# A change to a kernel

A Trainium2 kernel in raw Bass. Each change is traced through the code before it is run; then its result is given, and at the end why.

## The inputs

From the reference program:

~~~python
kernel_name = 'mk_gnn_resnorm_d4_gnn_r32_5e44c4'
~~~

The reference program's inputs, by name, type and shape:

~~~text
x: float32 [50000, 64]
src: int32 [50000]
dst: int32 [50000]
edge_attr_16: float32 [50000, 16]
edge_attr_64: float32 [50000, 64]
edge_type_3: int32 [50000]
edge_weight: float32 [50000]
node_type_2: int32 [50000]
L0_gnn_We1: float32 [192, 128]
L0_gnn_be1: float32 [128]
L0_gnn_We2: float32 [128, 64]
L0_gnn_be2: float32 [64]
L0_gnn_Wn1: float32 [192, 128]
L0_gnn_bn1: float32 [128]
L0_gnn_Wn2: float32 [128, 64]
L0_gnn_bn2: float32 [64]
L1_gnn_W: float32 [64, 64]
L1_gnn_b: float32 [64]
L2_gnn_W1: float32 [2, 64, 64]
L2_gnn_b1: float32 [2, 64]
L2_gnn_W2: float32 [2, 64, 64]
L2_gnn_b2: float32 [2, 64]
L2_gnn_W3: float32 [2, 64, 64]
L2_gnn_b3: float32 [2, 64]
L2_gnn_W4: float32 [2, 64, 64]
L2_gnn_b4: float32 [2, 64]
L2_gnn_W5: float32 [3, 16, 64]
L2_gnn_b5: float32 [3, 64]
L3_gnn_W: float32 [64, 192]
L3_gnn_b: float32 [64]
~~~

## The kernel

This version passes the check below. Parts that the changes do not touch are left out, as marked.

~~~python
import math
from contextlib import ExitStack, contextmanager
import concourse.bass as bass
from concourse import mybir
P = 128
N = 50000
D = 64
HID = 128
F_EDGE = 16
NODE_TYPES = 2
EDGE_TYPES = 3
TILES = 4
GROUP = TILES * P
GROUPS = 2 * -(-N // (2 * GROUP))
WIDE = 8
WIDE_GROUPS = GROUPS * TILES // WIDE
# ... lines 17 to 24 left out
WINDOW_TILES = WIDE + 1
# ... lines 26 to 48 left out
    def __init__(self, it, k, ahead=2):
        self.it, self.k, self.ahead = it, k, ahead
        self.g, self.h, self.round = it * 2 + k, k % 2, it + k // 2
# ... lines 52 to 71 left out
        self.it, self.made, self.base = 0, 0, 0
# ... lines 73 to 79 left out
        self.it, self.base, self.made = it, self.base + self.made, 0
    def leave(self, rounds):
        assert self.made == self.per_round, self.made
        self.it, self.base, self.made = 0, self.base + rounds * self.made, 0
class Turn:
    def __init__(self, it, k, fixed):
        self.it, self.k, self.fixed = it, k, fixed
        self.g, self.h, self.round = it * 2 + k, k % 2, it + k // 2
        self.tiles = bass.ds(self.g * WIDE, WIDE)
        self.exists = not fixed or 0 <= k < WIDE_GROUPS
    def at(self, d):
        return Turn(self.it, self.k + d, self.fixed)
# ... lines 92 to 115 left out
def build(nc, io):
    with ExitStack() as whole:
# ... lines 118 to 165 left out
        numbers_all = sb("numbers_all", [P, WIDE_GROUPS, 2, WINDOW_TILES])
        index_all = sb("index_all", [P, WIDE_GROUPS, 3, WINDOW_TILES], i32)
# ... lines 168 to 208 left out
        def edge_buffers(c, tag):
# ... lines 210 to 230 left out
            hw = eb("hw", [P, TILES, 2 * D])
# ... lines 232 to 404 left out
        def compare_bands(S, numbers, tiles=range(WINDOW_TILES)):
# ... lines 406 to 609 left out
        class Norm:
# ... lines 611 to 622 left out
            def scale(self, dve, link, out, g, std, done):
# ... lines 624 to 632 left out
        def projection_biases(centred):
            with ExitStack() as c:
                s = c.enter_context(phase_semaphores(nc, f"pb{int(centred)}_", ("loaded", "link")))
                b1234, rest, top = [c.enter_context(nc.sbuf_tensor(f"pb{int(centred)}_{n}", [PART_ROWS, WIDE, 4 * D], dt))
                                    for n, dt in (("b1234", f32), ("rest", f32), ("top", bf16))]
                mean = c.enter_context(nc.sbuf_tensor(f"pb{int(centred)}_mean", [PART_ROWS, WIDE], f32))
# ... lines 639 to 657 left out
        def general():
          with ExitStack() as only:
# ... lines 660 to 671 left out
            with ExitStack() as c:
# ... lines 673 to 681 left out
                degree, kept, not_positive, safe, root, rroot, at_least_1, positive = numbers(
# ... lines 683 to 845 left out
            def edge_sums(tag, gathered_from, sums, signed):
                before, adds_before = gathers_a, adds
                with ExitStack() as c:
# ... lines 849 to 861 left out
                    def _(pool):
                        def gather(t, h, it):
# ... lines 864 to 867 left out
                            index = gidx[h] if signed else idx[h]
# ... lines 869 to 968 left out
            with ExitStack() as c:
# ... lines 970 to 979 left out
                ntype, log = numbers("ntype", "log")
# ... lines 981 to 1146 left out
                def _(dve):
# ... lines 1148 to 1151 left out
                    def kept(b):
# ... lines 1153 to 1180 left out
            def edge_attention():
                with ExitStack() as c:
# ... lines 1183 to 1236 left out
                    def _(dve):
                        FW = F_EDGE * EDGE_TYPES
                        with dve.Fori(0, STEPS, 1) as it:
                            link, end = linker(dve, s["link"], it, 20)
                            for h in range(2):
# ... lines 1242 to 1273 left out
                                score = small[1][:, TILES:2 * TILES]
                                link(nc.vector.tensor_scalar(score, small[1][:, 0:TILES], HEAD_DIM ** -0.5, None, ALU.mult))
                                link(nc.vector.tensor_reduce(small[2][:, 0:TILES], score.unsqueeze(2), AX.X, ALU.max))
                                nc.vector.tensor_tensor(small[2][:, TILES:2 * TILES], score, small[2][:, 0:TILES], ALU.subtract).then_inc(s["score"], 1)
# ... lines 1278 to 1281 left out
                                nc.vector.tensor_tensor(msg[:, :, 0:D], hw[:, :, 0:D], over_features(small[5][:, 0:TILES]), ALU.mult).then_inc(s["msg"], 1)
# ... lines 1283 to 1335 left out
            with ExitStack() as c:
# ... lines 1337 to 1342 left out
                v, x3 = rows("v"), rows("x3_", D, 2)
# ... lines 1344 to 1346 left out
                x3_psum, pair_psum = bank[0], wide_bank[1:3]
# ... lines 1348 to 1392 left out
                        pool.tensor_copy(x_all[:, b.tiles, :], x3[b.h][:]).then_inc(s["kept"], 1)
# ... lines 1394 to 1463 left out
            with ExitStack() as c:
# ... lines 1465 to 1530 left out
                def _(dve):
# ... lines 1532 to 1536 left out
                    def step(b, first, last):
# ... lines 1538 to 1548 left out
                        dve.wait_ge(stored[b.h], b.round * 16 + stored_at[b.h])
# ... lines 1550 to 1555 left out
        def per_group(cols):
            return cols.unsqueeze(2).to_broadcast([P, WIDE, D])
        def first_node_stage():
            with ExitStack() as c:
# ... lines 1560 to 1569 left out
                v, scaled, tenth = rows("v"), rows("scaled"), rows("tenth")
                degree, safe = [c.enter_context(nc.sbuf_tensor(f"f0_{n}", [P, WIDE_GROUPS * WIDE], f32)) for n in ("degree", "safe")]
                positive = c.enter_context(nc.sbuf_tensor("f0_positive", [P, WIDE_GROUPS * WIDE], f32))
# ... lines 1573 to 1610 left out
                def _(pe):
                    def transposes(b):
                        if b.at(-1).exists:
                            pe.wait_ge(s["in_T"], b.g)
                        pe.wait_ge(loaded[b.h], b.round * 64 + 64)
# ... lines 1616 to 1667 left out
                    pe.wait_ge(s["scaled"], 3)
# ... lines 1669 to 1671 left out
                def _(act):
                    def inputs(b):
# ... lines 1674 to 1677 left out
                        nc.scalar.activation(receivedT[:], received_psum[:], ACT.Copy).then_inc(s["in_T"], 1)
                    def pairs_copied(b):
# ... lines 1680 to 1682 left out
                        nc.scalar.activation(x1T[:], pair_psum[:], ACT.Copy).then_inc(s["x1_T"], 1)
# ... lines 1684 to 1686 left out
                        nc.scalar.activation(tenth[:], x1[b.h][:], ACT.Copy, scale=ALPHA).then_inc(s["tenth"], 1)
# ... lines 1688 to 1692 left out
                    def step(b):
# ... lines 1694 to 1700 left out
                        if b.exists:
                            norm.act_square(act, b.g, s["centred"], s["square"])
# ... lines 1703 to 1709 left out
                def _(pool):
                    links = Links(pool, s["pool_link"], 2 * 3, passed)
                    link = links.link
                    def double(b):
                        if b.at(-2).exists:
                            pool.wait_ge(s["centred"], b.g - 1)
                        pool.wait_ge(loaded[b.h], b.round * 64 + 64)
# ... lines 1717 to 1720 left out
                    def own_part(b):
# ... lines 1722 to 1724 left out
                        if b.at(-2).exists:
                            pool.wait_ge(stored[b.h], b.round * 32)
                        pool.sem_inc(passed, 1)
                        link(pool.tensor_tensor(scaled[:], moved[b.h][:], per_group(dis_all[:, b.tiles]), ALU.mult))
                        link(pool.tensor_tensor(scaled[:], scaled[:], b_conv[:].unsqueeze(1).to_broadcast([P, WIDE, D]), ALU.add))
                        pool.wait_ge(s["tenth"], b.g + 1)
                        pool.tensor_tensor(own[b.h][:], scaled[:], tenth[:], ALU.add).then_inc(s["own"], 1)
                    def step(b):
                        if b.k == 0 and b.fixed:
# ... lines 1734 to 1738 left out
                        if b.exists:
                            pool.wait_ge(s["x1"], b.g + 1)
                            pool.sem_inc(passed, 1)
                            pool.tensor_copy(x_all[:, b.tiles, :], x1[b.h][:]).then_inc(s["kept"], 1)
                    pool.wait_ge(s["scaled"], 3)
# ... lines 1744 to 1747 left out
                def _(dve):
# ... lines 1749 to 1761 left out
                    for half in range(2):
                        part = Wpair[half * D:(half + 1) * D, half, :]
                        dve.tensor_scalar(part, part, 1.0 - ALPHA, None, ALU.mult).then_inc(s["scaled"], 1)
                    dve.tensor_scalar(b_conv[:], b_conv[:], 1.0 - ALPHA, None, ALU.mult).then_inc(s["scaled"], 1)
# ... lines 1766 to 1771 left out
                    def moved_rows(b):
                        dve.wait_ge(s["conv"], b.g + 1)
                        if b.at(-2).exists:
                            dve.wait_ge(s["own"], b.g - 1)
                            dve.wait_ge(stored[b.h], b.round * 32)
                        nc.vector.tensor_tensor(moved[b.h][:], wide_rows(pair_psum), per_group(dis_all[:, b.tiles]), ALU.mult
                                                ).then_inc(s["moved"], 1)
                    def step(b):
# ... lines 1780 to 1786 left out
                        if b.exists:
                            norm.variance(dve, link, b.g, s["square"], s["var"])
                            if b.at(-2).exists:
                                dve.wait_ge(s["own"], b.g - 1)
                                dve.wait_ge(s["kept"], b.g - 1)
                            norm.scale(dve, link, x1[b.h][:], b.g, s["std"], s["x1"])
# ... lines 1793 to 1796 left out
        class Sums:
            def __init__(self, c, tag, s):
                def buf(name, shape, dt=f32):
                    return [c.enter_context(nc.sbuf_tensor(f"{tag}{name}{h}", shape, dt)) for h in range(2)]
                K = WINDOW_TILES
                self.s = s
                self.index, self.S = buf("index", [P, K], i32), buf("S", [P, K, 3 * P], bf16)
                self.rest, self.third = buf("rest", [P, K, D]), buf("third", [P, K, D], bf16)
                self.numbers = buf("numbers", [P, 2, K])
            def take_index(self, b, column):
                nc.vector.tensor_scalar(self.index[b.h][:], index_all[:, bass.ds(b.g, 1), column, :].rearrange("p g k -> p (g k)"),
                                        1.0, None, ALU.mult).then_inc(self.s["index"], 1)
            def dve_remainder(self, dve, b, rows):
                if b.at(-2).exists:
                    dve.wait_ge(self.s["agg"], b.g - 1)
                nc.vector.tensor_tensor(self.rest[b.h][:], rows[:], high(rows[:]), ALU.subtract).then_inc(self.s["remainder"], 1)
# ... lines 1813 to 1827 stand in the diff
                    last.then_inc(self.s["S"], 1)
            def matmuls(self, pe, b, rows, to):
                pe.wait_ge(self.s["split"], b.g + 1)
                pe.wait_ge(self.s["S"], b.g + 1)
                pe.sem_inc(pe_passed, 1)
                parts = high(rows[:]), high(self.rest[b.h][:]), self.third[b.h][:]
                sum_bands(self.S[b.h], lambda k, part: parts[part][:, k, :], lambda t: to[:, t * D:(t + 1) * D]).then_inc(self.s["agg"], 1)
        SUM_NAMES = ("index", "numbers", "S", "remainder", "split", "agg", "rows_loaded0", "rows_loaded1", "link", "sp_passed")
        def message_stage():
            with ExitStack() as c:
                s = c.enter_context(phase_semaphores(nc, "m1_", (
                    "cols_loaded", "idx", "gathered0", "gathered1", "edges_loaded0", "edges_loaded1", "x_loaded0", "x_loaded1", "dst_loaded", "feat_loaded", "src_loaded",
                    "win_loaded", "rows_loaded", "transposed", "cat_T", "r", "r_first", "r_rest", "r_second", "r_split", "across",
                    "hidden", "hidden_T", "typed", "w", "w_out", "w_stored", "out", "msg", "remainder", "split", "in_remainder", "in_split",
                    "msg_stored0", "msg_stored1", "same", "scat_idx", "sums", "rows", "sent_done0", "sent_done1",
                    "win_f", "relative", "relative_stored", "columns", "kept_columns", "numbers", "S", "ew_parts", "agg", "recv", "recv_stored",
# ... lines 1844 to 1858 left out
                K = WINDOW_TILES
# ... lines 1860 to 1886 left out
                in_third, S = buf("in_third", [P, K, D + 4], bf16), buf("S", [P, K, 3 * P], bf16)
# ... lines 1888 to 1898 left out
                def _(sp):
                    def edges_of(b):
                        return bass.ds(b.g * (WIDE * P), WIDE * P)
                    def load_x(b):
# ... lines 1903 to 1905 left out
                        start = sp.value_load(node_starts[0:1, bass.ds(b.g, 1)], min_val=0, max_val=ROWS)
                        sp.dma_start(xT[b.h], io["x_T"][:, bass.ds(start, WINDOW)]).then_inc(x_loaded[b.h], 16)
# ... lines 1908 to 1913 left out
                    def load_window(b):
# ... lines 1915 to 1919 left out
                        start = sp.value_load(starts[0:1, bass.ds(b.g * WIDE, 1)], min_val=0, max_val=ROWS)
                        for to, name in ((win_i[0:K, :], "dst_lin"), (win_i[32:32 + K, :], "src_lin"), (win_f[64:64 + K, :], "ew_lin")):
                            sp.dma_start(to, io[name][bass.ds(start, WINDOW)].rearrange("(k p) -> k p", p=P)).then_inc(s["win_loaded"], 16)
# ... lines 1923 to 1927 left out
                    def load_receivers(b):
# ... lines 1929 to 1931 left out
                        sp.dma_start(dst_row[:].rearrange("p t j -> p (t j)"), edge_dst_t[bass.ds(b.g, 1), :].to_broadcast([P, WIDE * P])).then_inc(s["dst_loaded"], 16)
# ... lines 1933 to 1938 left out
                    def load_parts(b):
                        n = b.at(1) if b.at(1).exists else b
                        sp.wait_ge(msg_stored[n.h], (n.round + 1) * 16)
                        sp.sem_inc(s["sp_passed"], 1)
                        sp.wait_ge(msg_stored[1 - n.h], (n.at(-1).round + 1) * 16)
# ... lines 1944 to 1948 left out
                        sp.dma_start(in_rows, messages_t[bass.ds(start, WINDOW), :].rearrange("(k p) d -> p k d", p=P)).then_inc(s["rows_loaded"], 16)
                    def step(b):
# ... lines 1951 to 1981 left out
                        if b.exists:
                            sp.wait_ge(s["relative"], b.g + 1)
                            sp.sem_inc(s["sp_passed"], 1)
                            sp.dma_start(dst_rows_t[bass.ds(b.g, 1), :].rearrange("g (k p) -> (g k) p", p=P), relative[:]).then_inc(s["relative_stored"], 16)
# ... lines 1986 to 2032 left out
                def _(pe):
                    def transposes(b, half):
                        if b.at(-1).exists:
                            pe.wait_ge(s["cat_T"], b.g * 2 - 1 + half)
                        if half == 0:
                            pe.wait_ge(gathered[b.h], (b.round + 1) * (16 * WIDE))
# ... lines 2039 to 2042 left out
                    def receivers(b, i):
                        if i == 0:
                            pe.wait_ge(x_loaded[b.h], (b.round + 1) * 16)
# ... lines 2046 to 2051 left out
                    def hidden(b, half):
# ... lines 2053 to 2055 left out
                        if half == 0:
                            pe.wait_ge(edges_loaded[b.h], (b.round + 1) * 16)
# ... lines 2058 to 2225 left out
                def _(dve):
# ... lines 2227 to 2279 left out
                    def take_index(b):
                        if b.at(-2).exists:
                            dve.wait_ge(gathered[b.h], b.round * (16 * WIDE))
                            dve.wait_ge(s["scat_idx"], b.g - 1)
                        nc.vector.tensor_copy(idx[b.h][:], src_cols[:, b.tiles]).then_inc(s["idx"], 1)
# ... lines 2285 to 2320 left out
                        nc.vector.tensor_tensor(msg[b.h], wide_rows(edge_psum), be2[:].unsqueeze(1).to_broadcast([P, WIDE, D]), ALU.add).then_inc(s["msg"], 1)
# ... lines 2322 to 2342 left out
                    def window_rows(b):
# ... lines 2344 to 2349 left out
                        nc.vector.tensor_tensor(relative[:], win_f[0:K, :], row_base[:, bass.ds(b.g, 1)].to_broadcast([K, P]), ALU.subtract).then_inc(s["relative"], 1)
                    def keep_columns(b):
# ... lines 2352 to 2359 left out
                        nc.vector.scalar_tensor_tensor(of_group(index_all, 1), src, 2.0, negative[:], ALU.mult, ALU.add).then_inc(s["kept_columns"], 1)
                    def bands(b):
                        if b.at(-1).exists:
                            dve.wait_ge(s["agg"], b.g * 2)
                        nc.vector.tensor_scalar(numbers[:], numbers_all[:, bass.ds(b.g, 1), :, :].rearrange("p g n k -> p (g n) k"),
                                                1.0, None, ALU.mult).then_inc(s["numbers"], 1)
                        dve.wait_ge(s["numbers"], b.g + 1)
                        link(nc.vector.tensor_copy(ew_parts[:, :, 0], numbers[:, 1, :]))
                        link(nc.vector.tensor_tensor(ew_rest[:], numbers[:, 1, :], ew_parts[:, :, 0], ALU.subtract))
                        link(nc.vector.tensor_copy(ew_parts[:, :, 1], ew_rest[:]))
                        nc.vector.tensor_tensor(ew_parts[:, :, 2], ew_rest[:], ew_parts[:, :, 1], ALU.subtract).then_inc(s["ew_parts"], 1)
                        compare_bands(S, numbers).then_inc(s["S"], 1)
# ... lines 2372 to 2406 left out
        def convolution():
            with ExitStack() as c:
# ... lines 2409 to 2411 left out
                rows_loaded, own_loaded, types_loaded, h_stored = [[s[f"{n}{h}"] for h in range(2)] for n in (
                    "rows_loaded", "own_loaded", "types_loaded", "h_stored")]
                rows, numbers = wide_buffers(c, "f1_")
                K = WINDOW_TILES
# ... lines 2416 to 2419 left out
                o, neg, exped, v, centred, square = [rows(n) for n in ("o", "neg", "exped", "v", "centred", "square")]
                total, mean, sum_sq, log, rstd, rstd_1, rstd_0 = numbers("total", "mean", "sum_sq", "log", "rstd", "rstd_1", "rstd_0")
# ... lines 2422 to 2428 left out
                def _(sp):
# ... lines 2430 to 2434 left out
                    def load_types(b):
# ... lines 2436 to 2438 left out
                        sp.dma_start(types[b.h][:], io["ntype_rows"][:, bass.ds(b.g * P, P)]).then_inc(types_loaded[b.h], 16)
# ... lines 2440 to 2458 left out
                def _(pool):
                    def step(b):
                        if not b.exists:
                            return
                        pool.wait_ge(s["index"], b.g + 1)
# ... lines 2464 to 2466 left out
                        for k in range(K):
                            pool.indirect_dma_start(in_rows[b.h][:, k, :], None, y1_t,
                                                    bass.IndirectOffsetOnAxis(ap=sums.index[b.h][:, k:k + 1], axis=0)
                                                    ).then_inc(rows_loaded[b.h], 16)
# ... lines 2471 to 2506 left out
                def _(act):
                    act.preload_act_table_set("natural_log_exp_and_others")
                    def exponential(b):
                        act.wait_ge(s["o"], b.g + 1)
                        nc.scalar.activation(neg[:], o[:], ACT.Relu, scale=-1.0).then_inc(s["neg"], 1)
                        act.wait_ge(s["neg"], b.g + 1)
                        nc.scalar.activation(exped[:], neg[:], ACT.Exp, scale=-1.0).then_inc(s["exp"], 1)
                    def pair_copied(b, pair):
# ... lines 2515 to 2518 left out
                        nc.scalar.activation(h_out[:, 2 * pair:2 * pair + 2, :], out[:, :, 0:3 * D], ACT.Copy)
                        nc.scalar.activation(x_all[:, bass.ds(b.g * WIDE + 2 * pair, 2), :], out[:, :, 3 * D:4 * D], ACT.Copy).then_inc(s["h"], 1)
                    def root(b):
                        act.wait_ge(s["sum_sq"], b.g + 1)
                        nc.scalar.activation(log[:], sum_sq[:], ACT.Ln, bias=ln_eps[:, 0:1], scale=1.0 / D).then_inc(s["log"], 1)
                        act.wait_ge(s["log"], b.g + 1)
                        nc.scalar.activation(rstd[:], log[:], ACT.Exp, scale=-0.5).then_inc(s["rstd"], 1)
                    def squared(b):
                        act.wait_ge(s["centred"], b.g + 1)
                        nc.scalar.activation(square[:], centred[:], ACT.Square).then_inc(s["square"], 1)
                    def typed_copied(b):
# ... lines 2530 to 2532 left out
                        nc.scalar.activation(typedT[:], typed_psum[:], ACT.Copy).then_inc(s["typed_T"], 1)
# ... lines 2534 to 2552 left out
                def _(dve):
                    links = Links(dve, s["link"], 2 * 6)
                    link = links.link
                    def weigh(b):
                        if b.at(-2).exists:
                            dve.wait_ge(s["agg"], b.g - 1)
                        dve.wait_ge(rows_loaded[b.h], (b.round + 1) * 16 * K)
                        weights = numbers_all[:, bass.ds(b.g, 1), 1, :].rearrange("p g k -> p (g k)")
                        nc.vector.tensor_tensor(weighed[b.h][:], in_rows[b.h][:], weights.unsqueeze(2).to_broadcast([P, K, D]), ALU.mult).then_inc(s["weighed"], 1)
                    def convolved(b):
                        dve.wait_ge(s["agg"], b.g + 1)
                        dve.wait_ge(own_loaded[b.h], (b.round + 1) * 16)
                        link(nc.vector.tensor_tensor(o[:], wide_rows(agg_psum[b.h]), per_group(dis_all[:, b.tiles]), ALU.mult))
                        nc.vector.tensor_tensor(o[:], o[:], own[b.h][:], ALU.add).then_inc(s["o"], 1)
                    def centre(b):
                        dve.wait_ge(s["o"], b.g + 1)
                        dve.wait_ge(s["exp"], b.g + 1)
# ... lines 2570 to 2572 left out
                        nc.vector.scalar_tensor_tensor(centred[:], per_group(total[:]), -1.0 / D, v[:], ALU.mult, ALU.add).then_inc(s["centred"], 1)
                    def compare_types(b):
                        if b.at(-2).exists:
                            dve.wait_ge(s["proj"], b.g * 4 - 4)
                        dve.wait_ge(types_loaded[b.h], (b.round + 1) * 16)
                        nc.vector.tensor_scalar(onehotT[b.h][:], types[b.h][:], odd[0:PART_ROWS, 0:1], None, ALU.is_equal).then_inc(s["onehot"], 1)
                    def scale(b):
                        dve.wait_ge(s["rstd"], b.g + 1)
                        link(nc.vector.tensor_tensor(rstd_1[:], rstd[:], ntype_all_f[:, b.tiles], ALU.mult))
                        link(nc.vector.tensor_tensor(rstd_0[:], rstd[:], rstd_1[:], ALU.subtract))
                        if b.at(-1).exists:
                            dve.wait_ge(s["typed_psum"], b.g)
                        nc.vector.tensor_tensor(x_typed[:, :, D:2 * D], centred[:], per_group(rstd_1[:]), ALU.mult)
                        nc.vector.tensor_tensor(x_typed[:, :, 0:D], centred[:], per_group(rstd_0[:]), ALU.mult).then_inc(s["typed"], 1)
                    def step(b):
                        l = b.at(-1)
                        if b.k == 0 and b.fixed:
                            sums.take_index(b, 0)
                            sums.take_index(b.at(1), 0)
                            sums.bands(dve, b)
                        if l.exists:
                            convolved(l)
                        if b.exists:
                            weigh(b)
                            if b.at(2).exists:
                                sums.take_index(b.at(2), 0)
# ... lines 2599 to 2603 left out
                        if b.at(1).exists:
                            sums.bands(dve, b.at(1), 0)
                        if l.exists:
                            dve.wait_ge(s["square"], l.g + 1)
                            nc.vector.tensor_reduce(sum_sq[:], square[:], AX.X, ALU.add).then_inc(s["sum_sq"], 1)
                            compare_types(l)
                        if b.at(1).exists:
                            sums.bands(dve, b.at(1), 1)
                        if l.exists:
                            scale(l)
                    turns(dve, step, links)
# ... lines 2615 to 2621 stand in the diff
                rows, numbers = wide_buffers(c, "f2_")
                def buf(name, shape, dt=f32):
                    return c.enter_context(nc.sbuf_tensor(f"f2_{name}", shape, dt))
                K = WINDOW_TILES
                PAIRS = WIDE // 2
                msg = [buf(f"msg{h}", [P, K, D]) for h in range(2)]
                sums = Sums(c, "f2_", s)
                h24_rows, w_rows = [[buf(f"{n}{h}", [P, K, 2 * D]) for h in range(2)] for n in ("h24_rows", "w_rows")]
                across, dst_row = buf("across", [P, 3, WINDOW], bf16), [buf(f"dst_row{h}", [P, WINDOW], bf16) for h in range(2)]
                h3_own, h3_rest, h3_third = [buf(f"h3_own{h}", [P, WIDE, D]) for h in range(2)], buf("h3_rest", [P, WIDE, D]), buf("h3_third", [P, WIDE, D], bf16)
                score, top, below, exped, exp_total, quotient, weight = [buf(f"number{n}", [P, K]) for n in range(7)]
                centred = rows("centred")
                no_more_degrees = deg_count[:].rearrange("p t n -> p (t n)")
                square, x3 = [no_more_degrees[:, n * WIDE * D:(n + 1) * WIDE * D].rearrange("p (t d) -> p t d", t=WIDE) for n in range(2)]
                sum_sq, log, rstd = numbers("sum_sq", "log", "rstd")
                x3T = buf("x3T", [P, PAIRS * P])
                z_out, f_out = rows("z_out", 2 * D), rows("f_out")
                h3_psum, h3_last_psum, agg_psum, x3_psum, z_psum = bank[0], bank[1], bank[2:4], bank[4], bank[5:7]
                block = c.enter_context(nc.Block())
                @block.sync
# ... lines 2642 to 2648 stand in the diff
                    def load_nodes(b):
                        if b.at(-2).exists:
                            sp.wait_ge(s["h3_rows"], b.g - 1)
                            sp.sem_inc(s["sp_passed"], 1)
                        sp.dma_start(h3_own[b.h][:], rows_of(h3_t, b.g)).then_inc(nodes_loaded[b.h], 16)
                        sp.dma_start(dst_row[b.h][:], dst_rows_t[bass.ds(b.g, 1), :].to_broadcast([P, WINDOW])).then_inc(nodes_loaded[b.h], 16)
                    def store(b):
# ... lines 2656 to 2660 left out
                    def step(b):
                        n = b.at(1)
                        if b.k == 0 and b.fixed:
# ... lines 2664 to 2676 left out
                def _(pool):
                    def step(b):
                        if not b.exists:
                            return
                        pool.wait_ge(s["index"], b.g + 1)
# ... lines 2682 to 2684 left out
                        for k in range(K):
                            pool.indirect_dma_start(h24_rows[b.h][:, k, :], None, h24_t,
                                                    bass.IndirectOffsetOnAxis(ap=sums.index[b.h][:, k:k + 1], axis=0)
                                                    ).then_inc(rows_loaded[b.h], 16)
                    turns(pool, step)
                @block.tensor
                def _(pe):
                    def own_to_edges(b):
                        if b.at(-1).exists:
                            pe.wait_ge(s["product"], b.g)
# ... lines 2695 to 2706 left out
                    def product(b):
# ... lines 2708 to 2720 left out
                    def transposes(b):
                        if b.at(-1).exists:
                            pe.wait_ge(s["x3_T"], b.g)
                        pe.wait_ge(s["x3"], b.g + 1)
                        pe.sem_inc(pe_passed, 1)
                        for j in range(PAIRS):
                            ins = nc.tensor.transpose(x3_psum[:, j * P:(j + 1) * P], x3[:, 2 * j:2 * j + 2, :].rearrange("p t d -> p (t d)"), ident[:])
                        ins.then_inc(s["x3_psum"], 1)
                    def step(b):
                        ll, n = b.at(-2), b.at(1)
                        if b.k == 0 and b.fixed:
                            own_to_edges(b)
                        if ll.exists:
                            transposes(ll)
                            product(ll)
# ... lines 2736 to 2741 left out
                def _(act):
                    act.preload_act_table_set("natural_log_exp_and_others")
                    def pair_copied(b, j):
# ... lines 2745 to 2748 left out
                        nc.scalar.activation(z_out[:, 2 * j:2 * j + 2, :], out[:, :, 0:2 * D], ACT.Copy)
                        nc.scalar.activation(f_out[:, 2 * j:2 * j + 2, :], out[:, :, 2 * D:3 * D], ACT.Copy).then_inc(s["z_out"], 1)
                    def pairs_copied(b):
                        if b.at(-1).exists:
                            act.wait_ge(s["z"], b.g * PAIRS)
                        act.wait_ge(s["x3_psum"], b.g + 1)
                        nc.scalar.activation(x3T[:], x3_psum[:], ACT.Copy).then_inc(s["x3_T"], 1)
                    def squared(b):
                        act.wait_ge(s["centred"], b.g + 1)
                        nc.scalar.activation(square, centred[:], ACT.Square).then_inc(s["square"], 1)
                    def root(b):
                        act.wait_ge(s["sum_sq"], b.g + 1)
# ... lines 2761 to 2772 stand in the diff
                        if b.exists:
                            act.wait_ge(s["score"], b.g + 1)
                            nc.scalar.activation(exped[:], below[:], ACT.Exp, scale=HEAD_DIM ** -0.5).then_inc(s["exp"], 1)
                        if ll.exists:
# ... lines 2777 to 2782 stand in the diff
                            act.wait_ge(s["x3"], l.g + 1)
                            nc.scalar.activation(x_all[:, l.tiles, :], x3, ACT.Copy).then_inc(s["kept"], 1)
                    turns(act, step)
                @block.vector
                def _(dve):
                    links = Links(dve, s["link"], 2 * 5)
                    link = links.link
                    def compare_across(b):
                        if b.at(-1).exists:
                            dve.wait_ge(s["h3_rows"], b.g)
                        dve.wait_ge(nodes_loaded[b.h], (b.round + 1) * 32)
# ... lines 2794 to 2796 left out
                    def own_split(b):
                        if b.at(-1).exists:
                            dve.wait_ge(s["h3_rows"], b.g)
                        dve.wait_ge(nodes_loaded[b.h], (b.round + 1) * 32)
                        nc.vector.tensor_tensor(h3_rest[:], h3_own[b.h][:], high(h3_own[b.h][:]), ALU.subtract).then_inc(s["h3_remainder"], 1)
                        dve.wait_ge(s["h3_remainder"], b.g + 1)
                        nc.vector.tensor_tensor(h3_third[:], h3_rest[:], high(h3_rest[:]), ALU.subtract).then_inc(s["h3_split"], 1)
                    def scores(b):
# ... lines 2805 to 2814 stand in the diff
                        nc.vector.tensor_tensor(msg[b.h][:, 0:WIDE, :], h24[:, 0:WIDE, D:2 * D], wide_rows(h3_psum), ALU.mult)
                        nc.vector.tensor_tensor(msg[b.h][:, WIDE, :], h24[:, WIDE, D:2 * D], h3_last_psum[:, 0:D], ALU.mult).then_inc(s["product"], 1)
                        dve.wait_ge(s["product"], b.g + 1)
# ... lines 2818 to 2828 stand in the diff
                        if b.k == 0 and b.fixed:
                            sums.take_index(b, 0)
# ... lines 2831 to 2837 stand in the diff
                                dve.wait_ge(s["x3"], l.g)
                            nc.vector.tensor_tensor(centred[:], wide_rows(agg_psum[l.h]), x_all[:, l.tiles, :], ALU.add).then_inc(s["centred"], 1)
                        if b.exists:
                            scores(b)
                        if n.exists:
                            own_split(n)
                        if b.exists:
                            messages(b)
                            dve.wait_ge(s["msg"], b.g + 1)
                            sums.dve_remainder(dve, b, msg[b.h])
                            sums.dve_third(dve, b)
                        if l.exists:
                            dve.wait_ge(s["square"], l.g + 1)
# ... lines 2851 to 2864 stand in the diff
                s = c.enter_context(phase_semaphores(nc, "f3_", SUM_NAMES + (
                    "gathered0", "gathered1", "put0", "put1",
                    "o", "o_square", "o_sum_sq", "o_log", "o_scale", "centred", "square", "sum_sq", "log", "rstd", "y",
                    "own_loaded0", "own_loaded1", "y_stored0", "y_stored1")))
                rows_loaded, own_loaded, y_stored = [[s[f"{n}{h}"] for h in range(2)] for n in ("rows_loaded", "own_loaded", "y_stored")]
                rows, numbers = wide_buffers(c, "f3_")
                K = WINDOW_TILES
                sums = Sums(c, "f3_", s)
                gathered, put = [[s[f"{n}{h}"] for h in range(2)] for n in ("gathered", "put")]
                index = [c.enter_context(nc.sbuf_tensor(f"f3_senders{h}", [P, WIDE], i32)) for h in range(2)]
# ... lines 2875 to 2877 left out
                o, o_square, v, centred, square = [rows(n) for n in ("o", "o_square", "v", "centred", "square")]
                o_sum_sq, o_log, o_scale, total, sum_sq, log, rstd = numbers("o_sum_sq", "o_log", "o_scale", "total", "sum_sq", "log", "rstd")
# ... lines 2880 to 2882 left out
                def _(sp):
# ... lines 2884 to 2888 left out
                    def put_rows(b):
                        sp.wait_ge(gathered[b.h], (b.round + 1) * 16 * WIDE)
                        sp.sem_inc(s["sp_passed"], 1)
                        sp.dma_start(rows_of(gathered_t, b.g), sent[b.h][:]).then_inc(put[b.h], 16)
                    def load_rows(b):
# ... lines 2894 to 2896 left out
                        sp.wait_ge(put[b.h], (b.round + 1) * 16)
                        sp.sem_inc(s["sp_passed"], 1)
                        if b.at(1).exists:
                            sp.wait_ge(put[1 - b.h], (b.at(1).round + 1) * 16)
                        sp.sem_inc(s["sp_passed"], 1)
                        start = sp.value_load(starts[0:1, bass.ds(b.g * WIDE, 1)], min_val=0, max_val=ROWS)
                        sp.dma_start(in_rows[b.h][:], gathered_t[bass.ds(start, WINDOW), :].rearrange("(k p) d -> p k d", p=P)).then_inc(rows_loaded[b.h], 16)
# ... lines 2904 to 2906 left out
                    def step(b):
                        if b.k == 0 and b.fixed:
# ... lines 2909 to 2923 left out
                def _(pool):
                    def step(b):
                        if not b.exists:
                            return
                        if b.at(-2).exists:
                            pool.wait_ge(put[b.h], b.round * 16)
                            pool.sem_inc(passed, 1)
                        pool.wait_ge(s["index"], b.g + 1)
                        pool.sem_inc(passed, 1)
                        for t in range(WIDE):
                            pool.indirect_dma_start(sent[b.h][:, t, :], None, z3_halves,
                                                    bass.IndirectOffsetOnAxis(ap=index[b.h][:, t:t + 1], axis=0)
# ... lines 2936 to 2947 left out
                def _(act):
                    act.preload_act_table_set("natural_log_exp_and_others")
                    def step(b):
                        l = b.at(-1)
                        if l.exists:
# ... lines 2953 to 2957 left out
                            nc.scalar.activation(o_scale[:], o_log[:], ACT.Exp, scale=-0.5).then_inc(s["o_scale"], 1)
                            act.wait_ge(s["centred"], l.g + 1)
                            nc.scalar.activation(square[:], centred[:], ACT.Square).then_inc(s["square"], 1)
                            act.wait_ge(s["sum_sq"], l.g + 1)
                            nc.scalar.activation(log[:], sum_sq[:], ACT.Ln, bias=ln_eps[:, 0:1], scale=1.0 / D).then_inc(s["log"], 1)
                            act.wait_ge(s["log"], l.g + 1)
                            nc.scalar.activation(rstd[:], log[:], ACT.Exp, scale=-0.5).then_inc(s["rstd"], 1)
                    turns(act, step, drain=1)
                @block.vector
                def _(dve):
                    def take_index(b):
                        if b.at(-2).exists:
                            dve.wait_ge(gathered[b.h], b.round * 16 * WIDE)
                        nc.vector.tensor_copy(index[b.h][:], signed_senders[:, b.tiles]).then_inc(s["index"], 1)
                    links = Links(dve, s["link"], 2 * 5)
                    link = links.link
                    def step(b):
# ... lines 2975 to 2980 left out
                        if l.exists:
                            dve.wait_ge(s["agg"], l.g + 1)
                            dve.wait_ge(own_loaded[l.h], (l.round + 1) * 16)
                            link(nc.vector.tensor_tensor(o[:], wide_rows(agg_psum[l.h]), per_group(rcount_all[:, l.tiles]), ALU.mult))
                            nc.vector.tensor_tensor(o[:], o[:], own[l.h][:], ALU.add).then_inc(s["o"], 1)
                        if ll.exists:
                            dve.wait_ge(s["rstd"], ll.g + 1)
                            if ll.at(-2).exists:
                                dve.wait_ge(y_stored[ll.h], ll.round * 16)
                            nc.vector.tensor_tensor(y[ll.h][:], centred[:], per_group(rstd[:]), ALU.mult).then_inc(s["y"], 1)
                        if b.exists:
                            dve.wait_ge(rows_loaded[b.h], (b.round + 1) * 16)
# ... lines 2993 to 3002 left out
                        if l.exists:
# ... lines 3004 to 3009 left out
                            nc.vector.scalar_tensor_tensor(centred[:], per_group(total[:]), -1.0 / D, v[:], ALU.mult, ALU.add).then_inc(s["centred"], 1)
                        if b.at(1).exists:
                            sums.bands(dve, b.at(1), 1)
                        if l.exists:
                            dve.wait_ge(s["square"], l.g + 1)
                            nc.vector.tensor_reduce(sum_sq[:], square[:], AX.X, ALU.add).then_inc(s["sum_sq"], 1)
# ... lines 3016 to 3084 left out
~~~

## The check

Each version is built for the chip and then run in the instruction-level simulator with its race detector on. The run must end, and the outputs must be finite and agree with the reference within bounds. A version can fail by a data race, a semaphore race, a deadlock, NaN or inf, wrong values, a read of memory that it has not written, or a refusal by the build. The simulator fills memory that was never written with NaN and refuses most reads of bytes that still belong to an earlier tile.

## Change 1, to the kernel above

~~~diff
--- before.py
+++ after.py
@@ -1813,15 +1813,16 @@
             def dve_third(self, dve, b):
                 dve.wait_ge(self.s["remainder"], b.g + 1)
                 nc.vector.tensor_tensor(self.third[b.h][:], self.rest[b.h][:], high(self.rest[b.h][:]), ALU.subtract).then_inc(self.s["split"], 1)
-            def bands(self, dve, b, half=None):
+            def bands(self, dve, b, half=None, copied=False):
                 tiles = (range(5), range(5, WINDOW_TILES), range(WINDOW_TILES))[2 if half is None else half]
                 if half == 1:
                     compare_bands(self.S[b.h], self.numbers[b.h], tiles).then_inc(self.s["S"], 1)
                     return
                 if b.at(-2).exists:
                     dve.wait_ge(self.s["agg"], b.g - 1)
-                nc.vector.tensor_scalar(self.numbers[b.h][:], numbers_all[:, bass.ds(b.g, 1), :, :].rearrange("p g n k -> p (g n) k"),
-                                        1.0, None, ALU.mult).then_inc(self.s["numbers"], 1)
+                if not copied:
+                    nc.vector.tensor_scalar(self.numbers[b.h][:], numbers_all[:, bass.ds(b.g, 1), :, :].rearrange("p g n k -> p (g n) k"),
+                                            1.0, None, ALU.mult).then_inc(self.s["numbers"], 1)
                 dve.wait_ge(self.s["numbers"], b.g + 1)
                 last = compare_bands(self.S[b.h], self.numbers[b.h], tiles)
                 if half is None:
@@ -2615,7 +2616,7 @@
         def attention():
             with ExitStack() as c:
                 s = c.enter_context(phase_semaphores(nc, "f2_", SUM_NAMES + (
-                    "w_loaded0", "w_loaded1", "hw", "product", "score", "exp", "msg", "centred", "square", "sum_sq", "log", "rstd", "x3", "kept",
+                    "w_loaded0", "w_loaded1", "h4_sum", "h2_sum", "product", "score", "exp", "msg", "centred", "square", "sum_sq", "log", "rstd", "x3", "kept",
                     "x3_psum", "x3_T", "z", "z_out", "z_stored0", "z_stored1",
                     "nodes_loaded0", "nodes_loaded1", "across", "h3_remainder", "h3_split", "h3_rows")))
                 rows_loaded, w_loaded, z_stored, nodes_loaded = [[s[f"{n}{h}"] for h in range(2)] for n in ("rows_loaded", "w_loaded", "z_stored", "nodes_loaded")]
@@ -2642,7 +2643,7 @@
                 def _(sp):
                     def load_features(b):
                         if b.at(-2).exists:
-                            sp.wait_ge(s["hw"], b.g - 1)
+                            sp.wait_ge(s["h2_sum"], b.g - 1)
                         sp.sem_inc(s["sp_passed"], 1)
                         start = sp.value_load(starts[0:1, bass.ds(b.g * WIDE, 1)], min_val=0, max_val=ROWS)
                         sp.dma_start(w_rows[b.h][:], w5_t[bass.ds(start, WINDOW), :].rearrange("(k p) d -> p k d", p=P)).then_inc(w_loaded[b.h], 16)
@@ -2761,12 +2762,35 @@
                         nc.scalar.activation(log[:], sum_sq[:], ACT.Ln, bias=ln_eps[:, 0:1], scale=1.0 / D).then_inc(s["log"], 1)
                         act.wait_ge(s["log"], b.g + 1)
                         nc.scalar.activation(rstd[:], log[:], ACT.Exp, scale=-0.5).then_inc(s["rstd"], 1)
+                    def scaled(b):
+                        act.wait_ge(s["rstd"], b.g + 1)
+                        if b.at(-1).exists:
+                            act.wait_ge(s["kept"], b.g)
+                            act.wait_ge(s["x3_psum"], b.g)
+                        for t in range(WIDE):
+                            ins = nc.scalar.activation(x3[:, t, :], centred[:, t, :], ACT.Copy, scale=rstd[:, t:t + 1])
+                        ins.then_inc(s["x3"], 1)
+                    def numbers_copied(b):
+                        if b.at(-2).exists:
+                            act.wait_ge(s["S"], b.g - 1)
+                        nc.scalar.activation(sums.numbers[b.h][:], numbers_all[:, bass.ds(b.g, 1), :, :].rearrange("p g n k -> p (g n) k"), ACT.Copy
+                                             ).then_inc(s["numbers"], 1)
+                    def index_taken(b):
+                        act.wait_ge(rows_loaded[b.h], b.round * 16 * K)
+                        nc.scalar.activation(sums.index[b.h][:], index_all[:, bass.ds(b.g, 1), 0, :].rearrange("p g k -> p (g k)"), ACT.Copy
+                                             ).then_inc(s["index"], 1)
                     def step(b):
                         l, ll = b.at(-1), b.at(-2)
+                        if b.k == 0 and b.fixed:
+                            numbers_copied(b)
+                        if b.at(1).exists:
+                            numbers_copied(b.at(1))
                         if ll.exists:
                             pairs_copied(ll)
                         if l.exists:
                             squared(l)
+                        if b.at(2).exists:
+                            index_taken(b.at(2))
                         if ll.exists:
                             pair_copied(ll, 0)
                             pair_copied(ll, 1)
@@ -2777,6 +2801,7 @@
                             pair_copied(ll, 2)
                         if l.exists:
                             root(l)
+                            scaled(l)
                         if ll.exists:
                             pair_copied(ll, 3)
                         if l.exists:
@@ -2805,10 +2830,8 @@
                         dve.wait_ge(rows_loaded[b.h], (b.round + 1) * 16 * K)
                         dve.wait_ge(w_loaded[b.h], (b.round + 1) * 16)
                         h24 = h24_rows[b.h]
-                        nc.vector.tensor_tensor(h24[:], h24[:], w_rows[b.h][:], ALU.add).then_inc(s["hw"], 1)
-                        if b.at(2).exists:
-                            sums.take_index(b.at(2), 0)
-                        dve.wait_ge(s["hw"], b.g + 1)
+                        nc.vector.tensor_tensor(h24[:, :, D:2 * D], h24[:, :, D:2 * D], w_rows[b.h][:, :, D:2 * D], ALU.add).then_inc(s["h4_sum"], 1)
+                        dve.wait_ge(s["h4_sum"], b.g + 1)
                         dve.wait_ge(s["h3_rows"], b.g + 1)
                         if b.at(-2).exists:
                             dve.wait_ge(s["agg"], b.g - 1)
@@ -2818,11 +2841,13 @@
                         link(nc.vector.tensor_reduce(score[:], msg[b.h][:], AX.X, ALU.add))
                         link(nc.vector.tensor_reduce(top[:], score[:].unsqueeze(2), AX.X, ALU.max))
                         nc.vector.tensor_tensor(below[:], score[:], top[:], ALU.subtract).then_inc(s["score"], 1)
+                        nc.vector.tensor_tensor(h24[:, :, 0:D], h24[:, :, 0:D], w_rows[b.h][:, :, 0:D], ALU.add).then_inc(s["h2_sum"], 1)
                     def messages(b):
                         dve.wait_ge(s["exp"], b.g + 1)
                         link(nc.vector.tensor_reduce(exp_total[:], exped[:].unsqueeze(2), AX.X, ALU.add))
                         link(nc.vector.reciprocal(quotient[:], exp_total[:]))
                         link(nc.vector.tensor_tensor(weight[:], exped[:], quotient[:], ALU.mult))
+                        dve.wait_ge(s["h2_sum"], b.g + 1)
                         nc.vector.tensor_tensor(msg[b.h][:], h24_rows[b.h][:, :, 0:D], weight[:].unsqueeze(2).to_broadcast([P, K, D]), ALU.mult).then_inc(s["msg"], 1)
                     def step(b):
                         l, n = b.at(-1), b.at(1)
@@ -2831,7 +2856,7 @@
                             sums.take_index(n, 0)
                             own_split(b)
                             compare_across(b)
-                            sums.bands(dve, b)
+                            sums.bands(dve, b, copied=True)
                         if l.exists:
                             dve.wait_ge(s["agg"], l.g + 1)
                             if l.at(-1).exists:
@@ -2851,14 +2876,8 @@
                             nc.vector.tensor_reduce(sum_sq[:], square, AX.X, ALU.add).then_inc(s["sum_sq"], 1)
                         if n.exists:
                             compare_across(n)
-                        if l.exists:
-                            dve.wait_ge(s["rstd"], l.g + 1)
-                            if l.at(-1).exists:
-                                dve.wait_ge(s["kept"], l.g)
-                                dve.wait_ge(s["x3_psum"], l.g)
-                            nc.vector.tensor_tensor(x3, centred[:], per_group(rstd[:]), ALU.mult).then_inc(s["x3"], 1)
                         if n.exists:
-                            sums.bands(dve, n)
+                            sums.bands(dve, n, copied=True)
                     turns(dve, step, links)
         def signed_means():
             with ExitStack() as c:
~~~

### Trace

1. The hunks, in order:
- `Sums.bands` gains `copied`, which skips the DVE write of `numbers[b.h]` and its increment of `numbers`.
- The f2 list drops `hw` and adds `h4_sum` and `h2_sum`.
- `load_features` waits on `h2_sum`.
- ACT gains `scaled` (x3), `numbers_copied` (`sums.numbers`), and `index_taken` (`sums.index`), called from its step.
- `scores` splits the add over `h24` into columns D:2D (`h4_sum`) and, later, 0:D (`h2_sum`). The DVE call `take_index(b.at(2))` goes.
- `messages` waits on `h2_sum`.
- The DVE step uses `copied=True` and loses its x3 block with its waits on `rstd`, `kept`, `x3_psum`.

2. `numbers`: in f2 both DVE calls of `bands` pass `copied=True`, so all increments come from ACT. ACT step 0 writes groups 0 and 1 (values 1, 2), step 1 writes group 2 (value 3). DVE waits for `b.g + 1`: 1, 2, 3. Group 2 reuses buffer 0 after `act.wait_ge(s["S"], b.g - 1)`, which is 1. That value comes from the last comparison of group 0, and DVE is strict FIFO. At a middle step with b.g=20, ACT writes group 21 after S≥20, meaning bands of group 19 in DVE step 18. No cycle arises. At the end `b.at(1).exists` guards the copy just as `n.exists` guards `bands`. Production and use agree.

3. The split sum: does product read before its half is added? D:2D is added, then `dve.wait_ge(s["h4_sum"], b.g + 1)` precedes the products. Columns 0:D are first read in `messages`, after `h2_sum >= b.g + 1`. The `w_rows[b.h]` reload for group 2 waits for `h2_sum >= 1`, and by then both adds of group 0 are finished, since the first was waited on before. The gather's guard for `h24_rows` (lines 2682 to 2684) is left out; the final read of that buffer is still the `msg` instruction. Link use stays at two in `scores` and three in `messages`, five as in `2 * 5`. The data halves are covered.

4. x3 on ACT: `rstd[:, t:t + 1]` is [P, 1] SBUF fp32, and the Trainium skill's ScalarE page allows scale as a per-partition pointer operand. Eight activations cover t=0..7; the last increments x3, in FIFO order. For group 0 neither reuse wait applies. For group 1, `kept >= 1` and `x3_psum >= 1` protect the previous x3 from overwrite. PE issues `transposes(ll)` first in its step, and ACT has already taken `x3_psum` in `pairs_copied(ll)`, so the wait can be met.

5. With the DVE x3 block gone, what protects `centred`? The retained `dve.wait_ge(s["x3"], l.g)` stands before the next `centred` write: for l=1 it needs 1, which is `scaled(0)` complete. What protects `sum_sq` from overwrite under Ln? `scaled(0)` follows `rstd`, which follows `log`, and DVE has waited on x3 before it reaches the reduce. The same wait covers `rstd`. The removed waits leave no hole.

6. Could ACT's order block? In step b it does `squared(l)`, `index_taken(b+2)`, exp(b), `root(l)`, `scaled(l)`. Exp needs `score` from `scores(b)`; DVE's `centred` wait for group l needs x3 of l-1, issued in ACT's previous step. `sum_sq(l)` follows `messages(b)`, whose exp ACT issued before `root(l)`. `index_taken(b+2)` needs gather b, which needs index b+1, made two groups earlier. For b=0 that index is from DVE. Every wait has an earlier producer.

7. Is the index copy legal and exact? It is int32 to int32 in SBUF through ScalarE's fp32 arithmetic; the row numbers are at most 50000, below 2^24. `index_all` and `numbers_all` were filled in an earlier stage. The dynamic slice matches the DVE form that it replaces.

8. Index buffer reuse: `index_taken` for group 2 has round 1, so it waits `rows_loaded0 >= 16*9 = 144`, the whole gather of group 0. For group 3, `rows_loaded1 >= 144`. At b=20, group 22 has round 11, so 1584. The bytes being read are free in each case.

9. The count of `index` is now shared between two engines. DVE at k=0 issues `sums.take_index(b, 0)` and `sums.take_index(n, 0)`: D0 and D1. ACT adds A2 at its step 0, then A3. Pool waits `index >= 1` for group 0 and `index >= 2` for group 1. Is A2 ordered after D1?

10. ACT's path to A2 in step 0: `numbers_copied(0)` and `numbers_copied(1)` have no reuse wait; `ll` and `l` do not exist; then it waits for `rows_loaded0 >= 144`. That gather depends on `index >= 1`, which D0 alone satisfies. The first ACT wait on DVE work, `score`, comes after A2. No printed line makes A2 depend on D1.

11. So D0 and A2 can give the value 2 while D1 is outstanding, and Pool's wait for group 1 can be met by the wrong increment. Its gather would then read `sums.index[1]` without being ordered after D1. DVE issues D1 right after D0, while A2 needs nine indirect DMAs, so in measured time D1 should be first; but time is not an edge. In the old code D0, D1 and all later increments were on DVE's FIFO queue, so the second was always D1.

12. Does it recur later? A3 needs gather 1, itself released by the doubtful wait. The steady state is ACT only, so the fault starts in the prologue, at Pool's second turn.

13. Weighing: buffers, values and progress hold on the printed lines. The one open place is Pool's `index >= 2`, with D1 and A2 unordered. With a detector that follows dependencies, the forecast is a semaphore race on `index` in f2, ahead of the data race on `sums.index[1]` that would follow. The remaining doubt is whether the detector judges by possible orders or by the order that occurred, in which case the version would pass.

Verdict before the run: it fails with a semaphore race (chance of passing: 32 in 100).

### Result

The version failed with a semaphore race.

~~~text
SemaphoreRace: Activation (I-9266) increments semaphore 138:f2_index from 2 to 3 and is not ordered after Pool (I-7842)'s wait for it >= 2, which can be met by DVE (I-9646) (incremented it to 2) and also by this update: on hardware the wait may pass after either.
~~~

## Trying a fix

Steps 9 to 11 found this fault. I-9266 is the ACT increment of `f2_index` to 3 in `index_taken` for group 2; I-9646 is the DVE increment to 2 for group 1; I-7842 is Pool's wait for 2. Group 2's increment needs an edge from group 1's.

~~~diff
--- before.py
+++ after.py
@@ -2777,4 +2777,5 @@
                                              ).then_inc(s["numbers"], 1)
                     def index_taken(b):
+                        act.wait_ge(s["index"], b.g)
                         act.wait_ge(rows_loaded[b.h], b.round * 16 * K)
                         nc.scalar.activation(sums.index[b.h][:], index_all[:, bass.ds(b.g, 1), 0, :].rearrange("p g k -> p (g k)"), ACT.Copy
~~~

For group 2 the added wait asks for 2, which only the two DVE copies can supply, so the ACT increment follows both increments that Pool's wait counts. Later groups wait for ACT's own earlier count. The DVE prologue copies wait for nothing from ACT, so no cycle arises. Counts and space are unchanged. What remains is a fault hidden behind the first one, perhaps at the left-out guard of `h24_rows`. Chance of passing: 84 in 100.

The patched version passed the check.

The run confirms that the patched version passes, though it was not run on a chip. The patch cures the fault: the count that Pool takes for group 1 can now come only from the two DVE copies. For later groups the wait names ACT's own preceding copy. ACT's wait for `centred` in `squared(l)` already implies that copy, since DVE writes `centred` after its wait for the `exp` that ACT issued behind the copy, so no new order arises there. The forecast's `h24_rows` remark guesses at left-out lines, and no such fault appeared.

## Why change 1 failed

The message applies this rule: an increment that a wait for at least a count did not count is safe when it is ordered after the wait, or after the increments that the wait counted. A2 was ordered after neither Pool's wait for 2 nor D1. Before the change every `index` increment was on DVE's in-order queue.

On a chip, a late D1 would let gather 1 read offsets that are not yet written. But D1 directly follows D0 on DVE, while A2 needs nine DMAs, so actual harm is unproven (not run).

The trace in hindsight. Steps 9 to 11 decided it, and they hold. The message settles step 13's doubt: the detector judges by possible orders, since in the run DVE did make the 2. Recounted: 16 * 9 = 144, 11 * 144 = 1584, five links, S >= 20 for group 21.

Step 7's size of the row numbers and the earlier filling of `index_all` and `numbers_all` rest on left-out lines, as does step 3's guard for the gather buffer. The data race on `sums.index[1]` named in step 13 cannot arise in the patched version: Pool's second wait is met only once D1 is complete, although both prologue copies stay on DVE.

To carry over. When some increments of a counting semaphore are moved to another engine, check them against the increments that stay behind, such as the prologue's. For each wait, ask whether every increment that it does not count is ordered after the wait or after the increments that it counts; if neither, that increment can stand in for one still outstanding on the other engine.
